# A change to a kernel

A Trainium2 kernel in raw Bass. Each change is traced through the code before it is run; then its result is given, and at the end why.

## The inputs

From the reference program:

~~~python
kernel_name = 'mk_sandwich_d2_jaxref_r8_0720e9'
~~~

The reference program's inputs, by name, type and shape:

~~~text
L0_attn_h: float32 [2, 512, 256]
L0_attn_wq: float32 [2048, 256]
L0_attn_bq: float32 [2048]
L0_attn_wk: float32 [2048, 256]
L0_attn_bk: float32 [2048]
L0_attn_wv: float32 [2048, 256]
L0_attn_bv: float32 [2048]
L0_attn_wo: float32 [256, 2048]
L0_attn_bo: float32 [256]
L0_attn_ln_g: float32 [256]
L0_attn_ln_b: float32 [256]
L0_ffn_gate_W_packed: int32 [2048, 128]
L0_ffn_gate_scales: float32 [2048, 8]
L0_ffn_up_W_packed: int32 [2048, 128]
L0_ffn_up_scales: float32 [2048, 8]
L0_ffn_down_W_packed: int32 [256, 1024]
L0_ffn_down_scales: float32 [256, 64]
L1_attn_W_qkv: float32 [768, 256]
L1_attn_W_out: float32 [256, 256]
L1_ffn_lut: float32 [16]
L1_ffn_gate_idx: int32 [688, 256]
L1_ffn_up_idx: int32 [688, 256]
L1_ffn_down_idx: int32 [256, 688]
~~~

## The kernel

This version passes the check below. Parts that the changes do not touch are left out, as marked.

~~~python
from contextlib import ExitStack
import concourse.bass as bass
from concourse import mybir
ALU = mybir.AluOpType
ACT = mybir.ActivationFunctionType
AX_X = mybir.AxisListType.X
F32 = mybir.dt.float32
F16 = mybir.dt.float16
BF16 = mybir.dt.bfloat16
FP8 = mybir.dt.float8e4
I32 = mybir.dt.int32
P = 128
B, S, D = 2, 512, 256
TPB = S // P
KC = D // P
HEADS, DK = 16, 128
HD = HEADS * DK
LN_EPS = 1e-5
MASKED = -1e30
X_SCALE = 16.0
W_SCALE = 256.0
P_SCALE = 64.0
UNITS = B * HEADS
W_COLS = 1024
W_PIECES = 4 * HD * KC // W_COLS + 2
W_ORDER = (tuple((w, c * HD) for w in range(3) for c in range(KC)) + ((3, 0), (3, W_COLS))
           + tuple((w, c * HD + W_COLS) for w in range(3) for c in range(KC)) + ((3, 2 * W_COLS), (3, 3 * W_COLS))
           + ((4, 0), (4, W_COLS)))
QK_W = 2 * KC
FIRST_W = 3 * KC
PEELED = 5
DVE_W = ((6, 7), (8, 9), (10,), (12,), (14,), (15,), (), ())
POOL_W = ((), (), (11,), (13,), (), (), (16,), (17,))
ALL_POOL_W = sum(POOL_W, tuple(range(FIRST_W)))
MLP = 2048
M_TILES = MLP // P
NIBBLES = 2
Q_BLOCK = 32
Q_ROWS = Q_BLOCK // NIBBLES
Q_COLS = 512
Q_PIECES = 3 * MLP // Q_COLS
FP4_AS_FP8 = 64.0
DW = 1024
FT = D // P
ATT_SCALE = 16.0
CUM_EPS = 1e-9
OUT1_SCALE = (D // 16) ** -0.5
FFN_SCALE = 1 / W_SCALE
ATT1_SCALE = OUT1_SCALE / (ATT_SCALE * W_SCALE)
INTER = 688
I_TILES = -(-INTER // P)
LUT = 16
GU_COLS = KC * 2 * INTER
DOWN_COLS = I_TILES * D
HALF = P // 2
CHUNKS = tuple((c, min(512, GU_COLS - c)) for c in range(0, GU_COLS, 512)) + tuple(
    (GU_COLS + c, 512) for c in range(0, DOWN_COLS, 512))
LOOKUPS = 2 * len(CHUNKS)
LOOKUP_SLOTS = ((range(0, 4), 0), (range(9, 11), 8), (range(13, 16), 12))
SUMS = ((0, 0), (0, 1), (1, 0), (2, 0), (1, 1), (2, 1), (3, 0), (3, 1))
COPIED = ((0, 0), (0, 1), (2, 0), (3, 0))
NORMS = ((0, 0), (0, 1), (1, 0), (2, 0), (1, 1), (2, 1), (3, 0), (3, 1))
TURNS = ((0, 0), (0, 1), (1, 0), (1, 1), (2, 0), (3, 0), (2, 1), (3, 1))
def sandwich(nc, x_in, wqT, wkT, wvT, woT, bqT, bkT, bvT, bo, gT, bT, ropes, w1T, packed, scales, codes, lut, out):
    with ExitStack() as ctx:
        def sb(name, shape, dt):
            return ctx.enter_context(nc.sbuf_tensor(name, shape, dt))
        def sem(name):
            return ctx.enter_context(nc.semaphore(name))
        bank = [ctx.enter_context(nc.psum_tensor(f"bank{i}", [P, 512], F32)) for i in range(8)]
# ... lines 71 to 76 left out
        mv = sb("mv", [P, TPB, 2], F32)
        std = sb("std", [P, TPB], F32)
        rstd = sb("rstd", [P, TPB], F32)
        eps_ln = sb("eps_ln", [P, 1], F32)
        eps_ffn = sb("eps_ffn", [P, 1], F32)
        eps_out1 = sb("eps_out1", [P, 1], F32)
        xT = sb("xT", [P, 2, S], F32)
        stage = sb("stage", [P, 4, W_COLS], F32)
        xTh = sb("xTh", [P, KC, B * S], F16)
# ... lines 86 to 194 left out
        d_var = sem("d_var")
        a_std = sem("a_std")
        d_rstd = sem("d_rstd")
# ... lines 198 to 227 left out
        d_x = sem("d_x")
# ... lines 229 to 236 left out
        def w_piece(j):
            return W_ORDER[j]
        def w_high(j):
            w, c0 = w_piece(j)
            return wh[w][:, c0:c0 + W_COLS] if w < 4 else w1h[:, c0 // DW, :]
        def w_low(j):
            w, c0 = w_piece(j)
            return wl[w][:, c0:c0 + W_COLS] if w < 4 else w1l[:, c0 // DW, :]
        def lows_before(j):
            g = sum(i in ALL_POOL_W for i in range(j))
            return j - g, g
        def q_piece(j):
            c0 = j // 3 * Q_COLS
            return j % 3, slice(c0, c0 + Q_COLS)
        def lookup(s):
            c0, n = CHUNKS[s // 2]
            rows = slice(s % 2 * HALF, (s % 2 + 1) * HALF)
            if c0 < GU_COLS:
                return c0, n, rows, wh[3][rows, c0:c0 + n], wl[3][rows, c0:c0 + n]
            return c0, n, rows, w2dh[rows, c0 - GU_COLS:c0 - GU_COLS + n], w2dl[rows, c0 - GU_COLS:c0 - GU_COLS + n]
        def lookups_beside(m):
            for slots, first_lookup in LOOKUP_SLOTS:
                if m in slots:
                    s = first_lookup + 2 * (m - slots[0])
                    return s, s + 1
            return ()
        def unpack_beside(m):
            j = 3 * (m // 4 + 1) + m % 4
            return j if m % 4 < 3 and j < Q_PIECES else None
        def y_event(phase, b):
            k = NORMS.index((phase, b))
            return 2 * B + 2 * k - (b if phase == 3 else 0)
        def turn_bank(phase, b, c):
            return (proj_bank, S_bank[0])[c] if (phase, b) == (1, 0) else side_bank[c]
        def qkv_bank(n, w):
            return side_bank[(3 * (n % FT) + w) % 2]
        def i_rows(m):
            return min(P, INTER - m * P)
        def straight(cur, n):
            return cur is not None and isinstance(cur[2], int) and cur[2] == n
        def preparation(cur):
            if cur is None:
                return None
            n = cur[2]
            return {**{h: h + 1 for h in range(PEELED)}, HEADS: PEELED + 1, HEADS + 1: PEELED + 2}.get(n) if isinstance(n, int) else None
        def first(n):
            return isinstance(n, int) and n == 0
        block = ctx.enter_context(nc.Block())
        def pipeline(eng, step, after):
            def unit(n):
                return (n // HEADS, n % HEADS, n, n % 2) if 0 <= n < UNITS else None
            def around(n):
                return unit(n), unit(n + 1), unit(n - 1), unit(n - 2), unit(n - 3)
            step(*around(-1))
# ... lines 291 to 303 left out
        def _(sp):
            for b in range(B):
                sp.dma_start(x[:, b * TPB:(b + 1) * TPB, :], x_tok[:, b * TPB:(b + 1) * TPB, :]).then_inc(s_x[b], 16)
            for dst, src in ((ln_g, gT), (ln_b, bT), (bias_q, bqT), (bias_k, bkT), (bias_v, bvT)):
                sp.dma_start(dst[:, :], src).then_inc(s_small, 16)
            for j in range(W_PIECES):
                w, c0 = w_piece(j)
                if j >= 4:
                    by_dve, by_pool = lows_before(j - 3)
                    if j - 4 in ALL_POOL_W:
                        sp.wait_ge(g_wl, by_pool)
                    else:
                        sp.wait_ge(d_wl, by_dve)
                if w == 4:
                    src = w1_dram[:, c0 // DW, :]
                    dst = stage[:, j % 4, :]
                elif w < 3:
                    src = w_dram[w][:, c0 // HD, c0 % HD:c0 % HD + W_COLS]
                    dst = stage[:, j % 4, :]
                else:
                    src = w_dram[w][:, c0 // D:(c0 + W_COLS) // D, :]
                    dst = stage[:, j % 4, :].rearrange("p (h n) -> p h n", n=D)
                sp.dma_start(dst, src).then_inc(s_w[j % 4], 16)
                if j == 3:
                    sp.dma_start(rope[:, :, :], ropes.rearrange("f p s -> p f s")).then_inc(s_rope, 16)
                    sp.dma_start(bo_row[:, :], bo.partition_broadcast(P)).then_inc(s_bo, 16)
            sp.dma_start(lut_row[:, :], lut.partition_broadcast(P)).then_inc(s_lut, 16)
            by_dve, by_pool = lows_before(W_PIECES)
            sp.wait_ge(d_wl, by_dve)
            sp.wait_ge(g_wl, by_pool)
            for j in range(Q_PIECES):
                w, cols = q_piece(j)
                if j >= 4:
                    sp.wait_ge(g_w32, NIBBLES * (j - 3))
                sp.dma_start(raw[:, j % 4, :], packed[w, :, cols]).then_inc(s_raw[j % 4], 16)
                for g in range(P // Q_ROWS):
                    sp.dma_start(scl[g * Q_ROWS:(g + 1) * Q_ROWS, j % 4, :],
                                 scales[w, g, cols].partition_broadcast(Q_ROWS)).then_inc(s_raw[j % 4], 16)
            sp.wait_ge(d_acc, B)
            for s in range(LOOKUPS):
                if s >= 4:
                    sp.wait_ge(d_idx16, s - 3)
                c0, n, rows, _, _ = lookup(s)
                for h in range(2):
                    sp.dma_start(idx[h * HALF:(h + 1) * HALF, s % 4, 0:n], codes[rows, c0:c0 + n]).then_inc(s_idx[s % 4], 16)
            for b in range(B):
                sp.wait_ge(d_x, NORMS.index((3, b)) + 1)
                sp.dma_start(out_tok[:, b * TPB:(b + 1) * TPB, :], x[:, b * TPB:(b + 1) * TPB, :]).then_inc(s_out, 16)
            sp.wait_ge(s_out, 16 * B)
        @block.gpsimd
        def _(pool):
            pool.memset(identf[:, :], 0.0).then_inc(g_const, 1)
            pool.memset(identb[:, :], 0.0).then_inc(g_const, 1)
            pool.memset(maskb[:, :], 0.0).then_inc(g_const, 1)
            pool.memset(eps_ln[:, :], LN_EPS).then_inc(g_const, 1)
            pool.memset(eps_ffn[:, :], LN_EPS / FFN_SCALE ** 2).then_inc(g_const, 1)
            pool.memset(eps_out1[:, :], LN_EPS / ATT1_SCALE ** 2).then_inc(g_const, 1)
            pool.memset(zerob[:, :], 0.0).then_inc(g_const, 1)
            pool.wait_ge(g_const, 7)
# ... lines 363 to 367 left out
            pool.wait_ge(g_ident, 3)
            pool.tensor_tensor(twice[:, :], identf[:, 0:HALF], identf[:, HALF:P], ALU.add).then_inc(g_twice, 1)
            def low_w(j):
                pool.wait_ge(a_wh, j + 1)
                pool.tensor_tensor(w_low(j), stage[:, j % 4, :], w_high(j), ALU.subtract).then_inc(g_wl, 1)
            def residual(b):
                pool.wait_ge(s_bo, 16)
                pool.wait_ge(d_nrm, b + 1)
                for t in range(b * TPB, (b + 1) * TPB):
                    last = pool.tensor_tensor(xa[:, t, :], xa[:, t, :], bo_row[:, :], ALU.add)
                last.then_inc(g_res, 1)
            def prepare(k):
                for j in POOL_W[k]:
                    low_w(j)
                if k in (PEELED - 1, PEELED):
                    residual(k - PEELED + 1)
            for j in range(FIRST_W):
                low_w(j)
            pool.wait_ge(s_rope, 16)
            def step(cur, nxt, prev, prev2, prev3):
                if nxt:
                    b, h, u, p = nxt
                    for w in range(2):
                        pool.wait_ge(a_qk, 2 * u + (w + 1))
                        pool.tensor_tensor(rc[:, w, :], qf[:, w, :], rope[:, 2 * w, :], ALU.mult).then_inc(g_cos, 1)
                        if w == 0 and preparation(cur) is not None:
                            prepare(preparation(cur))
                        pool.wait_ge(g_cos, 2 * u + (w + 1))
                        pool.wait_ge(d_sin, 2 * u + (w + 1))
                        pool.tensor_tensor(rr[:, w, :], rc[:, w, :], rs[:, w, :], ALU.add).then_inc(g_rot, 1)
                    for w in range(2):
                        pool.wait_ge(a_qkh, 2 * u + (w + 1))
                        pool.tensor_tensor(qkl[:, p, w, :], rr[:, w, :], qkh[:, p, w, :], ALU.subtract).then_inc(g_qkl, 1)
            def scaled(j):
                pool.wait_ge(d_bits, 2 * j + 2)
                if j >= 2:
                    pool.wait_ge(d_fl, NIBBLES * (j - 1))
                for c in range(NIBBLES):
                    code = bits[j % 2][:, c, :].bitcast(FP8).rearrange("p (n e) -> p n e", e=4)[:, :, 0]
                    pool.tensor_tensor(w32[j % 2][:, c, :], code, scl[:, j % 4, :], ALU.mult).then_inc(g_w32, 1)
            def low_inter(n, rows=P):
                pool.wait_ge(a_ih, n + 1)
                pool.tensor_tensor(il[n % 2][0:rows, :], inter[0:rows, n % 2, :], ih[n % 2][0:rows, :],
                                   ALU.subtract).then_inc(g_il, 1)
            def features(n):
                for w in range(2):
                    pool.wait_ge(a_expo, 2 * n + w + 1)
                    pool.tensor_tensor(phi[n][:, w, :], pos[n][:, w, :], expo[n][:, w, :], ALU.add).then_inc(g_phi, 1)
            def numerator(n):
                pool.wait_ge(d_cum, n + 1)
                pool.tensor_tensor(num, phi[n][:, 0, :], kv_sum, ALU.mult).then_inc(g_num, 1)
            def low_att(n):
                pool.wait_ge(a_atth, n + 1)
                pool.tensor_tensor(attl[n % FT], att, atth[n % FT], ALU.subtract).then_inc(g_attl, 1)
            def after(n):
                if n == UNITS:
                    pool.wait_ge(g_qkl, 2 * UNITS)
                    for j in range(3):
                        scaled(j)
# ... lines 427 to 451 left out
                    low_att(FT + 1)
                low_inter(B * M_TILES + m, i_rows(m))
                if m == 3:
                    numerator(FT)
                    features(FT + 1)
            for m in range(I_TILES):
                low_inter(B * M_TILES + I_TILES + m, i_rows(m))
        @block.scalar
        def _(act):
            def std_of(event, eps=eps_ln):
                act.wait_ge(d_var, event + 1)
                act.activation(std[:, :], mv[:, :, 1], ACT.Sqrt, bias=eps[:, 0:1]).then_inc(a_std, 1)
            def std_y(phase, b):
                std_of(y_event(phase, b), eps_ln if (phase, b) in COPIED else eps_out1 if phase == 2 else eps_ffn)
            def std_x(phase, b):
                std_of(y_event(phase, b) + 1)
            act.wait_ge(g_const, 7)
            def high_xT0(b):
                for c in range(KC):
                    act.wait_ge(d_xT, b * KC + c + 1)
                    act.activation(xTh[:, c, b * S:(b + 1) * S], xT[:, c, :], ACT.Copy).then_inc(a_xTh, 1)
            def high_w(j):
                act.wait_ge(s_w[j % 4], 16 * (j // 4 + 1))
                last = act.activation(w_high(j), stage[:, j % 4, :], ACT.Copy, scale=W_SCALE)
                if j in ALL_POOL_W:
                    last = act.activation(stage[:, j % 4, :], stage[:, j % 4, :], ACT.Copy, scale=W_SCALE)
                last.then_inc(a_wh, 1)
            def prepare(k):
                for j in sorted(DVE_W[k] + POOL_W[k]):
                    high_w(j)
            std_of(0)
            high_w(0)
            high_w(1)
            std_of(1)
            high_w(2)
            high_w(3)
            high_xT0(0)
            for j in range(QK_W, FIRST_W):
                high_w(j)
            std_of(2)
            def step(cur, nxt, prev, prev2, prev3):
                def take(w):
                    b, h, u, p = nxt
                    act.wait_ge(t_qk, 2 * u + (w + 1))
                    if not first(u):
                        act.wait_ge(g_rot, 2 * u + (w - 1))
                    act.activation(qf[:, w, :], proj_bank[:, :], ACT.Identity, scale=1 / (X_SCALE * W_SCALE),
                                   bias=(bias_q, bias_k)[w][:, bass.ds(h, 1)]).then_inc(a_qk, 1)
                def exp(q):
                    b, h, u, p = cur
                    n = (q + 1) * P
                    act.wait_ge(d_max, 4 * u + (q + 1))
                    act.activation(prob[:, p, q, 0:n], S_bank[q % 2][:, 0:n], ACT.Exp, bias=nmax[:, p, q:q + 1],
                                   accum_out=psum_row[:, p, q:q + 1]).then_inc(a_exp, 1)
                def high_T(q):
                    b, h, u, p = prev
                    act.wait_ge(t_T, 4 * u + (q + 1))
                    act.activation(pTh[:, 0:q + 1, q * P:(q + 1) * P],
                                   T_bank[q % 2][:, 0:(q + 1) * P].rearrange("p (k n) -> p k n", n=P),
                                   ACT.Copy).then_inc(a_Th, 1)
                def high_qk(w):
                    b, h, u, p = nxt
                    act.wait_ge(g_rot, 2 * u + (w + 1))
                    act.activation(qkh[:, p, w, :], rr[:, w, :], ACT.Copy).then_inc(a_qkh, 1)
                if nxt:
                    take(0)
                if preparation(cur) not in (None, 1):
                    prepare(preparation(cur))
                if cur:
                    exp(0)
                    exp(1)
                if nxt:
                    take(1)
                if not cur and not prev and nxt:
                    std_of(3)
                if prev2:
                    b, h, u, p = prev2
                    act.wait_ge(t_pv, u + 1)
                    act.activation(oh[:, :], o_bank[:, :], ACT.Identity, bias=bias_v[:, bass.ds(h, 1)]).then_inc(a_oh, 1)
                if prev:
                    high_T(0)
                    high_T(1)
                if nxt:
                    high_qk(0)
                if straight(cur, HEADS + 3):
                    std_y(0, 0)
                if straight(cur, HEADS + 4):
                    std_x(0, 0)
                if cur:
                    exp(2)
                    exp(3)
                if nxt:
                    high_qk(1)
                if preparation(cur) == 1:
                    prepare(1)
                if prev:
                    high_T(2)
# ... lines 549 to 555 left out
            def high_fp4(j):
                w, cols = q_piece(j)
                for c in range(NIBBLES):
                    act.wait_ge(g_w32, NIBBLES * j + c + 1)
                    act.activation(fh[w][:, c, cols], w32[j % 2][:, c, :], ACT.Copy, scale=W_SCALE * FP4_AS_FP8).then_inc(a_fh, 1)
            def high_xT(phase, b):
                for c in range(KC):
                    act.wait_ge(t_xT, TURNS.index((phase, b)) * KC + c + 1)
                    act.activation(xTh[:, c, b * S:(b + 1) * S], turn_bank(phase, b, c)[:, :], ACT.Copy, scale=X_SCALE).then_inc(a_xTh, 1)
            def looked_up(s):
                c0, n, rows, w_h, w_l = lookup(s)
                act.wait_ge(t_lut, s + 1)
                act.activation(w_h, side_bank[1 - s % 2][0:HALF, 0:n], ACT.Copy)
                act.activation(w_l, side_bank[1 - s % 2][HALF:P, 0:n], ACT.Copy).then_inc(a_w2, 1)
            def gated(n, func, rows=P, between=lambda: None):
                act.wait_ge(t_gate, n + 1)
                if n >= 2:
                    act.wait_ge(d_inter, n - 1)
                act.activation(gel[0:rows, n % 2, :], G_bank[n % 2][0:rows, :], func,
                               scale=1 / (X_SCALE * W_SCALE)).then_inc(a_gelu, 1)
                between()
                act.wait_ge(d_inter, n + 1)
                if n >= 2:
                    act.wait_ge(t_down, n - 1)
                act.activation(ih[n % 2][0:rows, :], inter[0:rows, n % 2, :], ACT.Copy).then_inc(a_ih, 1)
            def exponents(n):
                for w in range(2):
                    act.wait_ge(t_qkv, 3 * n + w + 1)
                    if n:
                        act.wait_ge(g_phi, 2 * (n - 1) + w + 1)
                    act.activation(pos[n][:, w, :], qkv_bank(n, w)[:, :], ACT.Relu, scale=1 / (X_SCALE * W_SCALE)).then_inc(a_pos, 1)
                for w in range(2):
                    act.wait_ge(d_neg, 2 * n + w + 1)
                    act.activation(expo[n][:, w, :], neg[n][:, w, :], ACT.Exp, scale=1 / (X_SCALE * W_SCALE)).then_inc(a_expo, 1)
            def high_att(n):
                act.wait_ge(d_att, n + 1)
                if n >= FT:
                    act.wait_ge(t_out1, n // FT)
                act.activation(atth[n % FT], att, ACT.Copy).then_inc(a_atth, 1)
            def after(n):
                if n == UNITS + 1:
                    act.wait_ge(t_qk, 2 * UNITS)
                    act.wait_ge(t_v, UNITS)
                    high_fp4(0)
                    high_xT(1, 0)
                    high_fp4(1)
            act.wait_ge(d_vec, 3)
            pipeline(act, step, after)
            def beside_first(m):
                if m == 0:
                    high_fp4(2)
                if m == 2:
                    std_y(0, 1)
                if m == 9:
                    std_x(0, 1)
            def beside_second(m):
                if m == 1:
                    std_x(1, 0)
                if m == 12:
                    std_y(2, 0)
                if m == 13:
                    std_x(2, 0)
            def beside_third(m):
                if m == 0:
                    std_y(1, 1)
                if m == 1:
                    std_x(1, 1)
                if m == 2:
                    high_xT(2, 1)
                    exponents(FT)
                if m == 4:
                    high_att(FT)
                if m == 5:
                    high_att(FT + 1)
            def beside_fourth(m):
                if m == 1:
                    std_y(3, 0)
            for m in range(M_TILES):
                gated(m, ACT.Gelu_apprx_tanh, P, lambda: beside_first(m))
                if m and unpack_beside(m - 1):
                    high_fp4(unpack_beside(m - 1))
                if m == 13:
                    high_xT(1, 1)
            for m in range(M_TILES):
                gated(M_TILES + m, ACT.Gelu_apprx_tanh, P, lambda: beside_second(m))
                if m == 0:
                    std_y(1, 0)
                if m == 4:
                    high_xT(2, 0)
                if m == 5:
                    exponents(0)
                if m == 7:
                    high_att(0)
                    exponents(1)
                if m == 9:
                    high_att(1)
                for s in lookups_beside(m):
                    looked_up(s)
                if m == M_TILES - 1:
                    high_xT(3, 0)
            for m in range(I_TILES):
                gated(B * M_TILES + m, ACT.Silu, i_rows(m), lambda: beside_third(m))
                if m == 3:
                    exponents(FT + 1)
            std_y(2, 1)
            std_x(2, 1)
            high_xT(3, 1)
            for m in range(I_TILES):
                gated(B * M_TILES + I_TILES + m, ACT.Silu, i_rows(m), lambda: beside_fourth(m))
            std_y(3, 1)
        @block.vector
        def _(dve):
            for e in range(LUT // 2):
                for h in range(2):
                    dve.memset(entry[h * HALF:(h + 1) * HALF, e:e + 1], float(2 * e + h)).then_inc(d_entry, 1)
            dve.wait_ge(d_entry, LUT)
            def spread_of(event, src):
                for t in range(TPB):
                    last = dve.bn_stats(stats[:, t, :], src[t])
                last.then_inc(d_bn, 1)
                dve.wait_ge(d_bn, event + 1)
                for t in range(TPB):
                    last = dve.bn_aggr(mv[:, t, :], stats[:, t, :])
                last.then_inc(d_var, 1)
            def rstd_of(event):
                dve.wait_ge(a_std, event + 1)
                dve.reciprocal(rstd[:, :], std[:, :]).then_inc(d_rstd, 1)
                dve.wait_ge(d_rstd, event + 1)
            def normalised(dst, src):
                for t in range(TPB):
                    last = dve.tensor_scalar(dst[t], src[t], mv[:, t, 0:1], rstd[:, t:t + 1], ALU.subtract, ALU.mult)
                return last
            def row_tiles(a, b):
                return [a[:, b * TPB + t, :] for t in range(TPB)]
            def first_norm(b):
                dve.wait_ge(s_x[b], 16)
                spread_of(2 * b, row_tiles(x, b))
                rstd_of(2 * b)
                normalised(row_tiles(xa, b), row_tiles(x, b)).then_inc(d_z, 1)
            def second_spread(b):
                dve.wait_ge(d_z, b + 1)
                spread_of(2 * b + 1, row_tiles(xa, b))
            def second_norm(b):
                rstd_of(2 * b + 1)
                normalised(row_tiles(nrm, b), row_tiles(xa, b)).then_inc(d_nrm, 1)
            def both_xT0(b):
                for c in range(KC):
                    n = b * KC + c
                    dve.wait_ge(t_xT, n + 1)
                    dve.tensor_scalar(xT[:, c, :], T_bank[c][:, :], ln_g[:, c:c + 1], ln_b[:, c:c + 1],
                                      ALU.mult, ALU.add).then_inc(d_xT, 1)
                for c in range(KC):
                    dve.wait_ge(a_xTh, b * KC + c + 1)
                    dve.tensor_tensor(xTl[:, c, b * S:(b + 1) * S], xT[:, c, :], xTh[:, c, b * S:(b + 1) * S],
                                      ALU.subtract).then_inc(d_xTl, 1)
            def prepare(k):
                for j in DVE_W[k]:
                    dve.wait_ge(a_wh, j + 1)
                    dve.scalar_tensor_tensor(out=w_low(j), in0=stage[:, j % 4, :], scalar=W_SCALE, in1=w_high(j),
                                             op0=ALU.mult, op1=ALU.subtract).then_inc(d_wl, 1)
            first_norm(0)
            second_spread(0)
            second_norm(0)
            dve.wait_ge(s_small, 16 * 5)
            for v, scale in ((ln_g, X_SCALE), (ln_b, X_SCALE), (bias_v, P_SCALE)):
                dve.tensor_scalar(v[:, :], v[:, :], scale, None, ALU.mult).then_inc(d_vec, 1)
            dve.wait_ge(d_vec, 3)
            both_xT0(0)
            first_norm(1)
            dve.wait_ge(s_rope, 16)
            def unpacked(j):
                r, (low, high) = raw[:, j % 4, :], (bits[j % 2][:, c, :] for c in range(NIBBLES))
                dve.wait_ge(s_raw[j % 4], 16 * (1 + P // Q_ROWS) * (j // 4 + 1))
                if j >= 2:
                    dve.wait_ge(g_w32, NIBBLES * (j - 1))
                if j:
                    dve.wait_ge(d_bits, 2 * j)
                dve.tensor_scalar(low, r, 2, 0x1C, ALU.logical_shift_left, ALU.bitwise_and)
                dve.tensor_scalar(high, r, 2, 0x1C, ALU.logical_shift_right, ALU.bitwise_and)
                dve.tensor_scalar(sign, r, 4, 0x80, ALU.logical_shift_left, ALU.bitwise_and).then_inc(d_bits, 1)
            def signed(j):
                r, (low, high) = raw[:, j % 4, :], (bits[j % 2][:, c, :] for c in range(NIBBLES))
                dve.wait_ge(d_bits, 2 * j + 1)
                dve.tensor_tensor(low, low, sign, ALU.bitwise_or)
                dve.scalar_tensor_tensor(out=high, in0=r, scalar=0x80, in1=high,
                                         op0=ALU.bitwise_and, op1=ALU.bitwise_or).then_inc(d_bits, 1)
            def step(cur, nxt, prev, prev2, prev3):
                def top(q):
                    b, h, u, p = cur
                    dve.wait_ge(t_S, 4 * u + (q + 1))
                    dve.tensor_reduce(nmax[:, p, q:q + 1], S_bank[q % 2][:, 0:(q + 1) * P], AX_X, ALU.max,
                                      negate=True).then_inc(d_max, 1)
                def rotate(w):
                    b, h, u, p = nxt
                    dve.wait_ge(a_qk, 2 * u + (w + 1))
                    if not first(u):
                        dve.wait_ge(g_rot, 2 * u + (w - 1))
                    half = DK // 2
                    dve.tensor_tensor(rs[0:half, w, :], qf[half:DK, w, :], rope[half:DK, 2 * w + 1, :], ALU.mult)
                    dve.tensor_tensor(rs[half:DK, w, :], qf[0:half, w, :], rope[0:half, 2 * w + 1, :],
                                      ALU.mult).then_inc(d_sin, 1)
                def low_T(q):
                    b, h, u, p = prev
                    dve.wait_ge(a_Th, 4 * u + (q + 1))
                    dve.tensor_tensor(pTl[:, 0:q + 1, q * P:(q + 1) * P],
                                      T_bank[q % 2][:, 0:(q + 1) * P].rearrange("p (k n) -> p k n", n=P),
                                      pTh[:, 0:q + 1, q * P:(q + 1) * P], ALU.subtract).then_inc(d_Tl, 1)
# ... lines 763 to 774 left out
                if prev:
                    low_T(0)
                if prev2:
                    b, h, u, p = prev2
                    dve.wait_ge(a_oh, u + 1)
                    dve.scalar_tensor_tensor(out=ol[:, :], in0=o_bank[:, :], scalar=bias_v[:, bass.ds(h, 1)],
                                             in1=oh[:, :], op0=ALU.add, op1=ALU.subtract).then_inc(d_ol, 1)
                if prev:
                    low_T(1)
                if straight(cur, HEADS + 2):
                    attention_sums(0)
                if cur:
                    top(2)
                    top(3)
                if preparation(cur) is not None:
                    prepare(preparation(cur))
                if prev:
                    low_T(2)
                    if straight(prev, UNITS - 1):
                        signed(0)
                    b, h, u, p = prev
                    dve.wait_ge(a_vh, u + 1)
                    dve.scalar_tensor_tensor(out=vl[:, :], in0=o_bank[:, :], scalar=1 / (X_SCALE * W_SCALE),
                                             in1=vh[:, :], op0=ALU.mult, op1=ALU.subtract).then_inc(d_vl, 1)
                    low_T(3)
                if not cur and not prev and nxt:
                    both_xT0(1)
                    prepare(0)
                if cur:
                    b, h, u, p = cur
                    dve.wait_ge(a_exp, 4 * u + 4)
                    dve.reciprocal(rinv[:, p, :], psum_row[:, p, :]).then_inc(d_rinv, 1)
                    dve.wait_ge(d_rinv, u + 1)
                    for q in range(TPB):
                        row = prob[:, p, q, 0:(q + 1) * P]
                        dve.tensor_scalar(row, row, rinv[:, p, q:q + 1], P_SCALE, ALU.mult, ALU.mult).then_inc(d_prob, 1)
            def row_tile(banks, t):
                return banks[t // 2][:, t % 2 * D:t % 2 * D + D]
            def block_out(phase, b):
                if (phase, b) not in COPIED:
                    return [row_tile(side_bank if phase == 2 else acc_bank, t) for t in range(TPB)]
                src = nrm if (phase, b) == (3, 0) else y
                return [src[:, t, :] for t in range(TPB)]
            def take_sums(phase, b, banks, scale):
                for t, dst in enumerate(block_out(phase, b)):
                    if phase:
                        last = dve.tensor_scalar(dst, row_tile(banks, t), scale, None, ALU.mult)
                    else:
                        last = dve.scalar_tensor_tensor(out=dst, in0=row_tile(banks, t), scalar=scale,
                                                        in1=xa[:, b * TPB + t, :], op0=ALU.mult, op1=ALU.add)
                last.then_inc(d_acc, 1)
                dve.wait_ge(d_acc, SUMS.index((phase, b)) + 1)
            def add(phase, b):
                k = NORMS.index((phase, b))
                rstd_of(y_event(phase, b))
                last = normalised([y[:, t, :] for t in range(TPB)], block_out(phase, b))
                if (phase, b) in COPIED:
                    last.then_inc(d_y, 1)
                    dve.wait_ge(d_y, COPIED.index((phase, b)) + 1)
                else:
                    last.then_inc(d_acc, 1)
                    dve.wait_ge(d_acc, SUMS.index((phase, b)) + 1)
                for t in range(TPB):
                    last = dve.tensor_tensor(x[:, b * TPB + t, :], x[:, b * TPB + t, :], y[:, t, :], ALU.add)
                last.then_inc(d_x, 1)
            def spread_of_x(phase, b):
                dve.wait_ge(d_x, NORMS.index((phase, b)) + 1)
                spread_of(y_event(phase, b) + 1, row_tiles(x, b))
            def norm(phase, b):
                rstd_of(y_event(phase, b) + 1)
                normalised(row_tiles(nrm, b), row_tiles(x, b)).then_inc(d_nrm, 1)
            def attention_sums(b):
                dve.wait_ge(t_op, HEADS * (b + 1))
                dve.wait_ge(g_res, b + 1)
                take_sums(0, b, acc_bank, 1 / (P_SCALE * W_SCALE))
            def low_fp4(j):
                w, cols = q_piece(j)
                for c in range(NIBBLES):
                    dve.wait_ge(a_fh, NIBBLES * j + c + 1)
                    dve.scalar_tensor_tensor(out=fl[w][:, c, cols], in0=w32[j % 2][:, c, :], scalar=W_SCALE * FP4_AS_FP8,
                                             in1=fh[w][:, c, cols], op0=ALU.mult, op1=ALU.subtract).then_inc(d_fl, 1)
            def low_xT(phase, b):
                for c in range(KC):
                    dve.wait_ge(a_xTh, TURNS.index((phase, b)) * KC + c + 1)
                    dve.scalar_tensor_tensor(out=xTl[:, c, b * S:(b + 1) * S], in0=turn_bank(phase, b, c)[:, :], scalar=X_SCALE,
                                             in1=xTh[:, c, b * S:(b + 1) * S],
                                             op0=ALU.mult, op1=ALU.subtract).then_inc(d_xTl, 1)
            def lut_spread():
                dve.wait_ge(s_lut, 16)
# ... lines 864 to 877 left out
            def entries_hit(s):
# ... lines 879 to 888 left out
                last.then_inc(d_hot, 1)
            def product_of(n, rows=P):
                dve.wait_ge(a_gelu, n + 1)
                dve.wait_ge(t_up, n + 1)
                if n >= 2:
                    dve.wait_ge(g_il, n - 1)
                dve.scalar_tensor_tensor(out=inter[0:rows, n % 2, :], in0=U_bank[n % 2][0:rows, :],
                                         scalar=1 / (X_SCALE * W_SCALE), in1=gel[0:rows, n % 2, :],
                                         op0=ALU.mult, op1=ALU.mult).then_inc(d_inter, 1)
            def negatives(n):
                for w in range(2):
                    dve.wait_ge(a_pos, 2 * n + w + 1)
                    dve.tensor_scalar(neg[n][:, w, :], qkv_bank(n, w)[:, :], 0.0, None, ALU.min).then_inc(d_neg, 1)
            def denominator(n):
                dve.wait_ge(g_phi, 2 * n + 2)
                dve.tensor_tensor_scan(k_sum, ones, phi[n][:, 1, :], 0.0, ALU.mult, ALU.add).then_inc(d_den, 1)
                dve.wait_ge(d_den, 4 * n + 1)
                if n:
                    dve.wait_ge(d_att, n)
                dve.tensor_tensor(den, phi[n][:, 0, :], k_sum, ALU.mult).then_inc(d_den, 1)
                dve.wait_ge(d_den, 4 * n + 2)
                dve.tensor_scalar(den, den, CUM_EPS, None, ALU.add).then_inc(d_den, 1)
                dve.wait_ge(d_den, 4 * n + 3)
                dve.reciprocal(den, den).then_inc(d_den, 1)
            def weighted(n):
                dve.wait_ge(t_qkv, 3 * n + 3)
                dve.wait_ge(g_phi, 2 * n + 2)
                dve.scalar_tensor_tensor(out=kv, in0=qkv_bank(n, 2)[:, :], scalar=ATT_SCALE / (X_SCALE * W_SCALE),
                                         in1=phi[n][:, 1, :], op0=ALU.mult, op1=ALU.mult).then_inc(d_kv, 1)
                dve.wait_ge(d_kv, n + 1)
                if n:
                    dve.wait_ge(g_num, n)
                dve.tensor_tensor_scan(kv_sum, ones, kv, 0.0, ALU.mult, ALU.add).then_inc(d_cum, 1)
            def attend(n):
                dve.wait_ge(d_den, 4 * n + 4)
                dve.wait_ge(g_num, n + 1)
                if n:
                    dve.wait_ge(g_attl, n)
                dve.tensor_tensor(att, num, den, ALU.mult).then_inc(d_att, 1)
            def after(n):
                if n == HEADS + 2:
                    spread_of(y_event(0, 0), block_out(0, 0))
                if n == HEADS + 3:
                    add(0, 0)
                    spread_of_x(0, 0)
                if n == HEADS + 4:
                    norm(0, 0)
                if n == UNITS:
                    unpacked(1)
                    signed(1)
                if n == UNITS + 1:
                    low_fp4(0)
                    low_xT(1, 0)
                    low_fp4(1)
                    unpacked(2)
                    signed(2)
                if n == UNITS + 2:
                    attention_sums(1)
                    spread_of(y_event(0, 1), block_out(0, 1))
# ... lines 948 to 970 left out
            for m in range(M_TILES):
# ... lines 972 to 976 left out
                if m == 0:
                    dve.wait_ge(t_down, M_TILES)
                    spread_of(y_event(1, 0), block_out(1, 0))
                    add(1, 0)
# ... lines 981 to 1005 left out
                if m == 15:
                    low_xT(3, 0)
            dve.wait_ge(t_down, B * M_TILES)
            spread_of(y_event(1, 1), block_out(1, 1))
            for m in range(I_TILES):
# ... lines 1011 to 1033 left out
            norm(2, 1)
            dve.wait_ge(t_down, B * M_TILES + I_TILES)
            take_sums(3, 0, acc_bank, FFN_SCALE)
            low_xT(3, 1)
            for m in range(I_TILES):
# ... lines 1039 to 1041 left out
                if m == 1:
                    add(3, 0)
            dve.wait_ge(t_down, B * M_TILES + B * I_TILES)
            spread_of(y_event(3, 1), block_out(3, 1))
            add(3, 1)
        @block.tensor
        def _(pe):
            def product(dst, lhs, rhs, start, stop, skip=False):
                terms = ((lhs[0], rhs[0]), (lhs[0], rhs[1]), (lhs[1], rhs[0]))
                for i, (l, r) in enumerate(terms):
                    last = pe.matmul(dst, l, r, start=start and i == 0, stop=stop and i == 2, skip_group_check=skip)
                return last
            pe.wait_ge(g_ident, 3)
            def turn_norm0(b):
                pe.wait_ge(d_nrm, b + 1)
                for c in range(KC):
                    for t in range(TPB):
                        last = pe.transpose(T_bank[c][:, t * P:(t + 1) * P], nrm[:, b * TPB + t, c * P:(c + 1) * P],
                                            identf[:, :])
                    last.then_inc(t_xT, 1)
            def prepare(k):
                if k == 1:
                    pe.wait_ge(g_wl, FIRST_W)
                if k == 0:
                    turn_norm0(1)
                    pe.wait_ge(d_xT, B * KC)
                if k == PEELED:
                    pe.wait_ge(d_xTl, B * KC)
                    by_dve, by_pool = lows_before(W_PIECES - KC)
                    pe.wait_ge(d_wl, by_dve)
                    pe.wait_ge(g_wl, by_pool)
            turn_norm0(0)
            pe.wait_ge(d_xTl, KC)
            pe.wait_ge(g_wl, QK_W)
            def step(cur, nxt, prev, prev2, prev3):
                def scores(q):
                    b, h, u, p = cur
# ... lines 1079 to 1099 left out
                def project_v():
                    b, h, u, p = prev
                    if not first(u):
                        pe.wait_ge(d_ol, u)
                    for t in range(TPB):
                        for c in range(KC):
                            xs = [a[:, c, b * S + t * P:b * S + (t + 1) * P] for a in (xTh, xTl)]
                            ws = [a[2][:, bass.ds(h * DK + c * HD, DK)] for a in (wh, wl)]
                            last = product(o_bank[:, t * P:(t + 1) * P], xs, ws, c == 0, c == KC - 1)
                    last.then_inc(t_v, 1)
                def turn(q):
                    b, h, u, p = prev
                    pe.wait_ge(d_prob, 4 * u + (q + 1))
                    if q >= 2 or not first(u):
                        pe.wait_ge(d_Tl, 4 * u + (q - 1))
                    for k in range(q + 1):
                        last = pe.transpose(T_bank[q % 2][:, k * P:(k + 1) * P], prob[:, p, q, k * P:(k + 1) * P],
                                            identf[:, :])
                    last.then_inc(t_T, 1)
                def weigh():
                    b, h, u, p = prev2
                    pe.wait_ge(d_Tl, 4 * u + 4)
                    pe.wait_ge(d_vl, u + 1)
                    for k in range(TPB):
                        vs = [a[:, k * P:(k + 1) * P] for a in (vh, vl)]
                        ps = [a[:, k, k * P:S] for a in (pTh, pTl)]
                        last = product(o_bank[:, k * P:S], vs, ps, k == 0, k == TPB - 1)
                    last.then_inc(t_pv, 1)
                def out_project():
                    b, h, u, p = prev3
                    pe.wait_ge(d_ol, u + 1)
                    for t in range(TPB):
                        os_ = [a[:, t * P:(t + 1) * P] for a in (oh, ol)]
                        ws = [a[3][:, bass.ds(h * D, D)] for a in (wh, wl)]
                        last = product(acc_bank[t // 2][:, t % 2 * D:t % 2 * D + D], os_, ws, False, False, skip=True)
                    last.then_inc(t_op, 1)
# ... lines 1136 to 1163 left out
            def open_sums():
                for a in acc_bank:
                    pe.matmul(a[:, :], identb[:, :], zerob[:, :], start=True, stop=False, skip_group_check=True)
            def turn_norm(phase, b, cols):
                pe.wait_ge(d_nrm, B + NORMS.index((phase - 1, b)) + 1)
                k = TURNS.index((phase, b))
                for c in range(KC):
                    if k > B + 1 or (k == B + 1 and c == 0):
                        pe.wait_ge(d_xTl, (k - 1) * KC + c + 1)
                    for t in range(TPB):
                        last = pe.transpose(turn_bank(phase, b, c)[:, t * P:(t + 1) * P], nrm[:, b * TPB + t, cols(c)], identf[:, :])
                    last.then_inc(t_xT, 1)
            def x_parts(b, c):
                return [a[:, c, b * S:(b + 1) * S] for a in (xTh, xTl)]
            def even_odd(c):
                return slice(c, D, NIBBLES)
            def halves(c):
                return slice(c * P, (c + 1) * P)
# ... lines 1182 to 1211 left out
            def out_project1(b):
                pe.wait_ge(g_attl, FT * (b + 1))
                for t in range(TPB):
                    for f in range(FT):
                        parts = [a[f][:, t * P:(t + 1) * P] for a in (atth, attl)]
                        ws = [a[:, f, 3 * D:4 * D] for a in (w1h, w1l)]
                        last = product(side_bank[t // 2][:, t % 2 * D:t % 2 * D + D], parts, ws, f == 0, f == FT - 1)
                last.then_inc(t_out1, 1)
            def gate_up(n, m, b, weights, rows, beside):
                r = rows(m)
                if n >= 2:
# ... lines 1223 to 1233 left out
            def down(n, m, before, weights, rows):
                r = rows(m)
                if m == 0:
                    pe.wait_ge(d_acc, SUMS.index(before) + 1)
                    open_sums()
                pe.wait_ge(g_il, n + 1)
                ws = weights(2, m, 0)
                for t in range(TPB):
                    hs = [a[n % 2][0:r, t * P:(t + 1) * P] for a in (ih, il)]
                    last = product(row_tile(t), hs, ws, False, False, skip=True)
                last.then_inc(t_down, 1)
            def row_tile(t):
                return acc_bank[t // 2][:, t % 2 * D:t % 2 * D + D]
            def fp4_weights(b):
                def weights(w, m, c):
                    if b == 0 and m % 4 == 0 and c == 0:
                        pe.wait_ge(d_fl, NIBBLES * (m // 4 * 3 + w + 1))
                    if w < 2:
                        return [f[w][:, c, m * P:(m + 1) * P] for f in (fh, fl)]
                    return [f[2][:, m % NIBBLES, m // NIBBLES * D:(m // NIBBLES + 1) * D] for f in (fh, fl)]
                return weights
            def table_weights(w, m, c):
                if w < 2:
                    o = (c * 2 + w) * INTER + m * P
                    return [a[:, o:o + i_rows(m)] for a in (wh[3], wl[3])]
                return [a[0:i_rows(m), m * D:(m + 1) * D] for a in (w2dh, w2dl)]
            def beside_first(k):
                if k == 26:
                    turn_norm(1, 1, even_odd)
            def beside_second(k):
                if k == 9:
                    pe.wait_ge(a_w2, 8)
                    turn_norm(2, 0, halves)
                if k in (10, 11, 13, 14, 15, 17):
                    project1(0, (10, 11, 13, 14, 15, 17).index(k))
                if k == 23:
                    pe.wait_ge(a_w2, 12)
                    out_project1(0)
                if k < 2 * M_TILES and lookups_beside(k // 2):
                    look_up(lookups_beside(k // 2)[k % 2])
                if k == 2 * M_TILES - 1:
                    pe.wait_ge(a_w2, LOOKUPS)
                    turn_norm(3, 0, halves)
            def beside_third(k):
                if k == 4:
                    turn_norm(2, 1, halves)
                for i, slot in enumerate((5, 5, 7, 7, 7, 9)):
                    if k == slot:
                        project1(1, i)
            def after(n):
                if n == UNITS:
                    pe.wait_ge(a_qk, 2 * UNITS)
                    pe.wait_ge(a_exp, TPB * UNITS)
                    turn_norm(1, 0, even_odd)
# ... lines 1288 to 1322 left out
def kernel(**inputs):
# ... lines 1324 to 1333 left out
    def by_hidden(w):
        rows = w.shape[0]
        return w.reshape(rows, MLP // (NIBBLES * P), P, NIBBLES).transpose(0, 1, 3, 2).reshape(rows, MLP)
    def by_row(w, rows):
        return w.reshape(-1, rows, w.shape[1]).transpose(1, 0, 2).reshape(rows, -1)
# ... lines 1339 to 1357 left out
    args = [nc.dram_tensor(k, v.shape, mybir.dt.from_np(v.dtype), kind="ExternalInput").ap() for k, v in arrays.items()]
    args.append(nc.dram_tensor("out", (B, S, D), F32, kind="ExternalOutput").ap())
# ... lines 1360 to 1362 left out
~~~

## The check

Each version is built for the chip and then run in the instruction-level simulator with its race detector on. The run must end, and the outputs must be finite and agree with the reference within bounds. A version can fail by a data race, a semaphore race, a deadlock, NaN or inf, wrong values, a read of memory that it has not written, or a refusal by the build. The simulator fills memory that was never written with NaN and refuses most reads of bytes that still belong to an earlier tile. The race detector takes semaphore waits and drains, with what follows from them, as order. Queue order serves between TensorE's matmuls and transposes, except in the row-tile case below; on another engine it does not order a compute instruction's write after an earlier compute instruction's read, whatever the distance. It also counts as data races, when nothing orders them, two engines on one PSUM bank and 32-partition quadrant, reads included; two matmuls from different row tiles of one tiling mode into one bank and quadrant; and two Pool instructions in which different Q7 cores both read or both write the same 16 partitions, the cores being counted from each operand's start partition. A wait on an engine's compute instruction covers its earlier compute instructions. Most reads of SBUF or PSUM bytes last written under another tensor's name are refused, padding included.

## Change 1, to the kernel above

~~~diff
--- before.py
+++ after.py
@@ -12,6 +12,7 @@
 P = 128
 B, S, D = 2, 512, 256
 TPB = S // P
+PEELED = 7
 KC = D // P
 HEADS, DK = 16, 128
 HD = HEADS * DK
@@ -28,7 +29,7 @@
            + ((4, 0), (4, W_COLS)))
 QK_W = 2 * KC
 FIRST_W = 3 * KC
-PEELED = 5
+W_STEPS = 5
 DVE_W = ((6, 7), (8, 9), (10,), (12,), (14,), (15,), (), ())
 POOL_W = ((), (), (11,), (13,), (), (), (16,), (17,))
 ALL_POOL_W = sum(POOL_W, tuple(range(FIRST_W)))
@@ -278,7 +279,7 @@
             if cur is None:
                 return None
             n = cur[2]
-            return {**{h: h + 1 for h in range(PEELED)}, HEADS: PEELED + 1, HEADS + 1: PEELED + 2}.get(n) if isinstance(n, int) else None
+            return {**{h: h + 1 for h in range(W_STEPS)}, HEADS: W_STEPS + 1, HEADS + 1: W_STEPS + 2}.get(n) if isinstance(n, int) else None
         def first(n):
             return isinstance(n, int) and n == 0
         block = ctx.enter_context(nc.Block())
@@ -379,8 +380,8 @@
             def prepare(k):
                 for j in POOL_W[k]:
                     low_w(j)
-                if k in (PEELED - 1, PEELED):
-                    residual(k - PEELED + 1)
+                if k in (W_STEPS - 1, W_STEPS):
+                    residual(k - W_STEPS + 1)
             for j in range(FIRST_W):
                 low_w(j)
             pool.wait_ge(s_rope, 16)
@@ -458,13 +459,6 @@
                 low_inter(B * M_TILES + I_TILES + m, i_rows(m))
         @block.scalar
         def _(act):
-            def std_of(event, eps=eps_ln):
-                act.wait_ge(d_var, event + 1)
-                act.activation(std[:, :], mv[:, :, 1], ACT.Sqrt, bias=eps[:, 0:1]).then_inc(a_std, 1)
-            def std_y(phase, b):
-                std_of(y_event(phase, b), eps_ln if (phase, b) in COPIED else eps_out1 if phase == 2 else eps_ffn)
-            def std_x(phase, b):
-                std_of(y_event(phase, b) + 1)
             act.wait_ge(g_const, 7)
             def high_xT0(b):
                 for c in range(KC):
@@ -479,16 +473,13 @@
             def prepare(k):
                 for j in sorted(DVE_W[k] + POOL_W[k]):
                     high_w(j)
-            std_of(0)
             high_w(0)
             high_w(1)
-            std_of(1)
             high_w(2)
             high_w(3)
             high_xT0(0)
             for j in range(QK_W, FIRST_W):
                 high_w(j)
-            std_of(2)
             def step(cur, nxt, prev, prev2, prev3):
                 def take(w):
                     b, h, u, p = nxt
@@ -522,8 +513,6 @@
                     exp(1)
                 if nxt:
                     take(1)
-                if not cur and not prev and nxt:
-                    std_of(3)
                 if prev2:
                     b, h, u, p = prev2
                     act.wait_ge(t_pv, u + 1)
@@ -533,10 +522,6 @@
                     high_T(1)
                 if nxt:
                     high_qk(0)
-                if straight(cur, HEADS + 3):
-                    std_y(0, 0)
-                if straight(cur, HEADS + 4):
-                    std_x(0, 0)
                 if cur:
                     exp(2)
                     exp(3)
@@ -604,22 +589,7 @@
             def beside_first(m):
                 if m == 0:
                     high_fp4(2)
-                if m == 2:
-                    std_y(0, 1)
-                if m == 9:
-                    std_x(0, 1)
-            def beside_second(m):
-                if m == 1:
-                    std_x(1, 0)
-                if m == 12:
-                    std_y(2, 0)
-                if m == 13:
-                    std_x(2, 0)
             def beside_third(m):
-                if m == 0:
-                    std_y(1, 1)
-                if m == 1:
-                    std_x(1, 1)
                 if m == 2:
                     high_xT(2, 1)
                     exponents(FT)
@@ -627,9 +597,6 @@
                     high_att(FT)
                 if m == 5:
                     high_att(FT + 1)
-            def beside_fourth(m):
-                if m == 1:
-                    std_y(3, 0)
             for m in range(M_TILES):
                 gated(m, ACT.Gelu_apprx_tanh, P, lambda: beside_first(m))
                 if m and unpack_beside(m - 1):
@@ -637,9 +604,7 @@
                 if m == 13:
                     high_xT(1, 1)
             for m in range(M_TILES):
-                gated(M_TILES + m, ACT.Gelu_apprx_tanh, P, lambda: beside_second(m))
-                if m == 0:
-                    std_y(1, 0)
+                gated(M_TILES + m, ACT.Gelu_apprx_tanh)
                 if m == 4:
                     high_xT(2, 0)
                 if m == 5:
@@ -657,12 +622,9 @@
                 gated(B * M_TILES + m, ACT.Silu, i_rows(m), lambda: beside_third(m))
                 if m == 3:
                     exponents(FT + 1)
-            std_y(2, 1)
-            std_x(2, 1)
             high_xT(3, 1)
             for m in range(I_TILES):
-                gated(B * M_TILES + I_TILES + m, ACT.Silu, i_rows(m), lambda: beside_fourth(m))
-            std_y(3, 1)
+                gated(B * M_TILES + I_TILES + m, ACT.Silu, i_rows(m))
         @block.vector
         def _(dve):
             for e in range(LUT // 2):
@@ -677,9 +639,9 @@
                 for t in range(TPB):
                     last = dve.bn_aggr(mv[:, t, :], stats[:, t, :])
                 last.then_inc(d_var, 1)
-            def rstd_of(event):
-                dve.wait_ge(a_std, event + 1)
-                dve.reciprocal(rstd[:, :], std[:, :]).then_inc(d_rstd, 1)
+            def rstd_of(event, eps=LN_EPS):
+                dve.wait_ge(d_var, event + 1)
+                dve.tensor_scalar(rstd[:, :], mv[:, :, 1], eps, -0.5, ALU.add, ALU.mult).then_inc(d_rstd, 1)
                 dve.wait_ge(d_rstd, event + 1)
             def normalised(dst, src):
                 for t in range(TPB):
@@ -826,7 +788,7 @@
                 dve.wait_ge(d_acc, SUMS.index((phase, b)) + 1)
             def add(phase, b):
                 k = NORMS.index((phase, b))
-                rstd_of(y_event(phase, b))
+                rstd_of(y_event(phase, b), LN_EPS if (phase, b) in COPIED else LN_EPS / ATT1_SCALE ** 2 if phase == 2 else LN_EPS / FFN_SCALE ** 2)
                 last = normalised([y[:, t, :] for t in range(TPB)], block_out(phase, b))
                 if (phase, b) in COPIED:
                     last.then_inc(d_y, 1)
@@ -834,9 +796,8 @@
                 else:
                     last.then_inc(d_acc, 1)
                     dve.wait_ge(d_acc, SUMS.index((phase, b)) + 1)
-                for t in range(TPB):
-                    last = dve.tensor_tensor(x[:, b * TPB + t, :], x[:, b * TPB + t, :], y[:, t, :], ALU.add)
-                last.then_inc(d_x, 1)
+                rows = x[:, b * TPB:(b + 1) * TPB, :]
+                dve.tensor_tensor(rows, rows, y[:, :, :], ALU.add).then_inc(d_x, 1)
             def spread_of_x(phase, b):
                 dve.wait_ge(d_x, NORMS.index((phase, b)) + 1)
                 spread_of(y_event(phase, b) + 1, row_tiles(x, b))
@@ -926,12 +887,13 @@
                     dve.wait_ge(g_attl, n)
                 dve.tensor_tensor(att, num, den, ALU.mult).then_inc(d_att, 1)
             def after(n):
-                if n == HEADS + 2:
+                if n == HEADS + 3:
                     spread_of(y_event(0, 0), block_out(0, 0))
-                if n == HEADS + 3:
+                if n == HEADS + 4:
                     add(0, 0)
+                if n == HEADS + 5:
                     spread_of_x(0, 0)
-                if n == HEADS + 4:
+                if n == HEADS + 6:
                     norm(0, 0)
                 if n == UNITS:
                     unpacked(1)
~~~

### Trace

**Step 1. Inventory.**
- Constants: `PEELED` goes from 5 to 7 and moves up. A new `W_STEPS = 5` takes its place in `preparation` and in Pool's `prepare`. PE's `if k == PEELED:` is not in the diff.
- ScalarE: `std_of`, `std_y`, `std_x` and every call go, with their waits on `d_var`, their increments of `a_std` and their writes of `std`. Three `beside` hooks shrink or vanish.
- VectorE: `rstd_of(event, eps)` now waits on `d_var` and writes `rstd` from `mv[:, :, 1]` with one `tensor_scalar`.
- VectorE: `add` passes an epsilon immediate and does the residual add in one [128, 4, 256] instruction.
- VectorE: the (0,0) spread, add, second spread and norm move to `HEADS + 3` through `HEADS + 6`.

**Step 2. PEELED = 7 against PE's prepare.** `preparation` maps units 0..4 to k = 1..5, unit 16 to 6 and unit 17 to 7. Before, PE's `k == PEELED` block ran at unit 4; now it runs at unit 17. It waits on `d_xTl` >= 4 and on the lows of pieces 0..15. Can PE now read `wl` or batch 1's `xTl` unordered?

DVE pieces 6, 7, 8, 9, 10, 12, 14 and 15 are written in DVE's `prepare`, at the latest in unit 4's step, ahead of that step's `d_prob` increments. PE's `turn` waits `d_prob, 4 * u + (q + 1)`, and a wait on an engine's compute instruction covers its earlier compute instructions.

Pool's pieces 11 and 13 are made in `prepare(2)` and `prepare(3)`, before that step's `g_rot`. ScalarE's `high_qk(0)` waits on that `g_rot` before `exp(2)`; DVE waits `a_exp, 4 * u + 4` before `d_prob`. So the chain Pool, ScalarE, DVE, PE reaches `turn` long before head 8 needs pieces 8..13. Batch 1's `xTl` is made in DVE's first step, under the same cover. The late wait at unit 17 asks for values already reached, so it cannot hang either.

**Step 3. The moved `after` calls.** Does `after(22)` occur with an integer? `pipeline` is partly left out. The new top of 7 makes HEADS + PEELED - 1 = 22, exactly the last moved slot, as 20 was with 5. Nothing printed contradicts it. The reader, PE's `turn_norm(1, 0, ...)`, comes at `UNITS` = 32 and waits on `d_nrm`, so the later norm is in time. `attention_sums(0)` at unit 18 has already copied the sums into `y`, so PE may reuse `acc_bank` meanwhile.

**Step 4. Ordering around `rstd` and `mv`.** `spread_of` increments `d_var` on the last `bn_aggr`; `rstd_of` waits `d_var, event + 1`. The event numbers are 0..3 for the first norms, then `y_event(0, 0)` = 4 and its x event 5. Each wait names the aggregate just issued.

Could the write of `rstd` overtake an earlier `normalised` still reading it? That reader precedes the awaited aggregate on DVE, so the wait covers it. The next `bn_aggr` overwrites `mv` only after waiting on `d_bn`, whose increment lies after the earlier readers. `normalised` reads `rstd` after `d_rstd, event + 1`.

**Step 5. Waits lost on ScalarE and DVE.** DVE formerly gained order after ScalarE through `a_std`. Remaining DVE writes to bytes ScalarE reads: `xT` (guarded by `a_xTh`), `inter` (guarded by `g_il`, itself after `a_ih`), `nmax` (`a_exp`). ScalarE's own PSUM reads keep their waits, `t_xT`, `t_gate`, `t_lut` and `t_qkv` among them. No remaining ScalarE instruction reads what the Sqrt wrote, and no printed DVE line waits on `a_std` any more, so nothing waits for ever. `gated(M_TILES + m, ACT.Gelu_apprx_tanh)` uses the defaults `rows=P` and an empty `between`.

**Step 6. The fused residual add.** `rows` is [128, 4, 256] and `y[:, :, :]` is [128, 4, 256]. Both are SBUF fp32 starting at partition 0, so the two inputs share a quadrant. `y` is complete through the `d_y` or `d_acc` wait. One increment of `d_x` per call remains, so SP's and `spread_of_x`'s counts hold.

**Step 7. What the new `rstd` computes.** `dve.tensor_scalar(rstd[:, :], mv[:, :, 1], eps, -0.5, ALU.add, ALU.mult)` gives (var + eps) * -0.5. The removed pair gave 1 / sqrt(var + eps). With var = 1 the new value is about -0.5 instead of 1; with var = 65536 it is -32768 instead of 1/256. A power was needed; a multiply stands there. All norms are affected, and no other line undoes it. The results cannot agree.

**Step 8. Finite or not?** The Vector result lets scale grow with the cube of the input. Early on it is mild: unit-variance x gives `xa` near 0.5, `nrm` near 0.06, all finite.

Non-copied phases normalise raw sums. `FFN_SCALE` is 1/256, so (1,b) sums of true spread s have raw spread 256 s, and y becomes 256 s * (0.33 + 32768 s²), the 0.33 from eps.

For (2,1), also not in `COPIED`, `ATT1_SCALE` is 0.25 / 4096, so the raw spread is 16384 s and eps is about 2684. Then y is 16384 s * (1342 + 1.3e8 s²). With s = 0.001 that is about 2.4e4, and x takes it on.

The following `norm(2, 1)` sees var near 6e8, rstd near -3e8, and `nrm` near 7e12. Even s = 1e-5 gives y near 220, var near 48000 and `nrm` near 5e6.

`high_xT(3, 1)` then writes `xTh`, declared `F16`, with `scale=X_SCALE` = 16. That is far beyond fp16's 65504, so inf results. `low_xT` subtracts the inf from a finite value and gives -inf; the products of `xTh` and `xTl` add infinities of both signs, which makes NaN. The Trainium skill does not say whether an overflowing fp16 write saturates; if it did, wrong finite values would remain.

**Step 9. Weighing.** Ordering, counts and operand legality close in steps 2 to 6, with the unseen part of `pipeline` the one open place. The certain fault is step 7: a multiply by -0.5 where an inverse square root is needed. Its size, cubed at each norm and fed through fp16 copies, makes inf and NaN the forecast over merely finite wrong values.

Verdict before the run: it produces NaN or inf (chance of passing: 2 in 100).

### Result

The version produced NaN or inf.

~~~text
NonfiniteError: xTh has 65536 nonfinite elements, 100%
~~~

## Trying a fix

Step 7 found the fault, and step 8 its path into `xTh`. The 65536 elements at 100% match one [128, 512] chunk write of `high_xT`; the message names no phase. The repair must supply the power in `rstd_of`, which serves every norm.

~~~diff
--- before.py
+++ after.py
@@ -642,5 +642,5 @@
             def rstd_of(event, eps=LN_EPS):
                 dve.wait_ge(d_var, event + 1)
-                dve.tensor_scalar(rstd[:, :], mv[:, :, 1], eps, -0.5, ALU.add, ALU.mult).then_inc(d_rstd, 1)
+                dve.tensor_scalar(rstd[:, :], mv[:, :, 1], eps, -0.5, ALU.add, ALU.pow).then_inc(d_rstd, 1)
                 dve.wait_ge(d_rstd, event + 1)
             def normalised(dst, src):
~~~

With `ALU.pow` the instruction gives (var + eps) to the power -0.5, as the removed Sqrt and reciprocal did, so the norms stay near unit spread and the fp16 copies are finite. No count or allocation changes. What could remain is a race hidden by the early stop, in the later `PEELED` wait or the moved norms with their left-out loop code, or a refusal of the power. Steps 2 to 6 speak against an ordering fault. Chance of passing: 93 in 100.

The patched version was refused by the build.

~~~text
DOES NOT COMPILE: (TensorScalarPtr: I-2103)Source Kernel "kernel:"File "kernel.py",line 644 [INTERNAL_ERROR] [NCC_IXCG864] ISA check failed
 6# 0x000055638994159B in bin/walrus_driver
[cut]
~~~

### A second try, on top of the first

The run confirms the arithmetic fault, but the first patch fell short: the build refuses its form. The message is cut after the stack, yet its `TensorScalarPtr` at line 644 is, counted through the diff's last hunks, the `dve.tensor_scalar` in `rstd_of`. The same instruction built with `ALU.mult`, so on VectorE the ISA check rejects `ALU.pow`. The repair must supply an inverse square root from accepted operations. Restoring Sqrt on ScalarE would undo the change, and moving the power to Pool would place new waits in its queue. VectorE can do it alone: a first guess from the fp32 bit pattern, then three Newton steps y * (1.5 - 0.5 * v * y * y). `std` is free to hold v and `mv[:, :, 1]` can be scratch. Each dependent instruction needs a wait, counted on `d_rstd`, whose only printed waits are in `rstd_of`.

~~~diff
--- before.py
+++ after.py
@@ -642,6 +642,18 @@
             def rstd_of(event, eps=LN_EPS):
                 dve.wait_ge(d_var, event + 1)
-                dve.tensor_scalar(rstd[:, :], mv[:, :, 1], eps, -0.5, ALU.add, ALU.pow).then_inc(d_rstd, 1)
-                dve.wait_ge(d_rstd, event + 1)
+                v, t, r = std[:, :], mv[:, :, 1], rstd[:, :]
+                dve.tensor_scalar(v, t, eps, None, ALU.add).then_inc(d_rstd, 1)
+                dve.wait_ge(d_rstd, 11 * event + 1)
+                dve.tensor_scalar(rstd[:, :].bitcast(I32), std[:, :].bitcast(I32), -0.5, 1597463007.0,
+                                  ALU.mult, ALU.add).then_inc(d_rstd, 1)
+                dve.wait_ge(d_rstd, 11 * event + 2)
+                for i in range(3):
+                    done = 11 * event + 3 * i + 2
+                    dve.scalar_tensor_tensor(out=t, in0=r, scalar=-0.5, in1=r, op0=ALU.mult, op1=ALU.mult).then_inc(d_rstd, 1)
+                    dve.wait_ge(d_rstd, done + 1)
+                    dve.tensor_tensor(t, t, v, ALU.mult).then_inc(d_rstd, 1)
+                    dve.wait_ge(d_rstd, done + 2)
+                    dve.scalar_tensor_tensor(out=r, in0=t, scalar=1.5, in1=r, op0=ALU.add, op1=ALU.mult).then_inc(d_rstd, 1)
+                    dve.wait_ge(d_rstd, done + 3)
             def normalised(dst, src):
                 for t in range(TPB):
~~~

Only add and multiply remain, so the refused power is gone. The guess is within about 4 percent and three Newton steps bring it to fp32 rounding. Eleven increments per event match the waits, and `normalised` still finds its means in `mv[:, t, 0:1]`. The risks are the int32 views with float immediates, a left-out wait on `d_rstd`, and an ordering fault elsewhere that the early stops hid. The first is the heaviest. Chance of passing: 80 in 100.

The patched version passed the check.

The patched version passed, so three Newton steps are accurate enough for the check and no ordering fault showed; it was not run on a chip. "The run confirms the arithmetic fault" came too early: the first patch was never run, and the `NonfiniteError` names only `xTh`; this passing version is what bears the fault out. It cures the fault and keeps the norms off ScalarE, but gives up the single instruction: each norm now takes eleven dependent ones. "the ISA check rejects `ALU.pow`" is an inference, since the message names only the instruction; the passing run never tests it.

## Why change 1 failed

The deciding rule comes from the code: `ALU.mult` is a multiply, and a constant of -0.5 gives an inverse root only as an exponent. Before the change ScalarE's `ACT.Sqrt` and VectorE's `dve.reciprocal`, ordered by `a_std`, supplied it. A chip would compute the same wrong norms, so it is harmed too (not run). The second fault lay in the first patch: the build's ISA check must accept every instruction, and it refused the VectorE `tensor_scalar` with `ALU.pow`.

The trace in hindsight. Step 7 decided it, and step 8 carried it to the fp16 copy. Step 8's figures recount: eps 2684 for phase 2, y near 2.4e4 and `nrm` near 7e12 at s = 0.001.

Step 1 miscounts: four `beside` hooks shrink or vanish (`beside_first` and `beside_third` shrink, `beside_second` and `beside_fourth` go), not three; nothing rests on it. Step 8 picked `high_xT(3, 1)` on a guessed spread s; the message does not say which turn failed, and (1,0) is already an uncopied phase that could overflow an earlier one. Its path from inf through the products to NaN was not needed, since `xTh` itself is reported. The saturation doubt is likely settled against saturation, for the simulator only.

Step 5's list leaves out `neg`, `att` and `bias_v`. Steps 2 and 3 are borne out in the check: the patched version keeps `PEELED` = 7 and the moved slots up to `HEADS + 6`, and it passes. Step 7's "A power was needed" holds for the arithmetic; the patched version reaches it without a power operation.

To carry over. When a square root and reciprocal are folded into one two-operation instruction, evaluate it for var = 1 and for a large variance: a constant of -0.5 gives an inverse root only under a power operation, not under `ALU.mult`. Then follow the wrong scale to the first fp16 write, and do not assume that the build accepts the power operation on that engine.
